# A change to a kernel

A Trainium2 kernel in raw Bass. Each change is traced through the code before it is run; then its result is given, and at the end why.

## The inputs

From the reference program:

~~~python
kernel_name = 'mk_adaln_d1_jaxref_r8_377d10'
_drawn_inputs = setup_inputs
def setup_inputs(seed: int=0):
    np.random.seed(seed)
    _w = jnp.asarray
    def _L0_attn_setup():
        import jax, jax.numpy as jnp
        import numpy as np
        B, T, C = (4, 512, 128)
        key = jax.random.key(seed)
        x = jax.random.normal(key, (B, T, C), dtype=jnp.float32)
        return {'x': x}
    _L0_attn_in = _L0_attn_setup()
    def _L0_ffn_setup():
        import jax, jax.numpy as jnp
        import numpy as np
        B, SEQ, D, E, F = (4, 128, 128, 8, 512)
        CAPACITY = 2
        key = jax.random.key(seed)
        ks = jax.random.split(key, 8)
        x = jax.random.normal(ks[0], (B, SEQ, D), jnp.float32)
        gate_weight = jax.random.normal(ks[1], (E, D), jnp.float32) * 0.006
        W1 = jax.random.normal(ks[2], (E, D, F), jnp.float32) * (1.0 / np.sqrt(D))
        b1 = jnp.zeros((E, F), jnp.float32)
        W2 = jax.random.normal(ks[3], (E, F, D), jnp.float32) * (1.0 / np.sqrt(F))
        b2 = jnp.zeros((E, D), jnp.float32)
        Ws1 = jax.random.normal(ks[4], (D, F), jnp.float32) * (1.0 / np.sqrt(D))
        bs1 = jnp.zeros((F,), jnp.float32)
        Ws2 = jax.random.normal(ks[5], (F, D), jnp.float32) * (1.0 / np.sqrt(F))
        bs2 = jnp.zeros((D,), jnp.float32)
        return {'x': x, 'gate_weight': gate_weight, 'W1': W1, 'b1': b1, 'W2': W2, 'b2': b2, 'Ws1': Ws1, 'bs1': bs1, 'Ws2': Ws2, 'bs2': bs2}
    _L0_ffn_in = _L0_ffn_setup()
    _L0_c = _w((lambda *s: np.random.randn(*s).astype(np.float32) * 0.05)(2, 128))
    _L0_wmod = _w((lambda *s: np.random.randn(*s).astype(np.float32) * 0.05)(128, 6 * 128) * 128 ** (-0.5))
    _d = {'L0_attn_x': _L0_attn_in['x'], 'L0_ffn_gate_weight': _L0_ffn_in['gate_weight'], 'L0_ffn_W1': _L0_ffn_in['W1'], 'L0_ffn_b1': _L0_ffn_in['b1'], 'L0_ffn_W2': _L0_ffn_in['W2'], 'L0_ffn_b2': _L0_ffn_in['b2'], 'L0_ffn_Ws1': _L0_ffn_in['Ws1'], 'L0_ffn_bs1': _L0_ffn_in['bs1'], 'L0_ffn_Ws2': _L0_ffn_in['Ws2'], 'L0_ffn_bs2': _L0_ffn_in['bs2'], 'L0_c': _L0_c, 'L0_wmod': _L0_wmod}
    _x0 = _d['L0_attn_x']
    _d['L0_attn_x'] = jax.random.normal(jax.random.fold_in(jax.random.key(seed), 1), (2, 2048, 128), dtype=_x0.dtype)
    del _x0
    return _d
def setup_inputs(seed=0):
    import zlib
    import numpy as np
    out = dict(_drawn_inputs(seed))
    spreads = {'L0_ffn_b1': (0.0, 2.0),
     'L0_ffn_b2': (0.0, 0.8),
     'L0_ffn_bs1': (0.0, 0.515),
     'L0_ffn_bs2': (0.0, 0.34)}
    factors = {}
    for name, (base, spread) in spreads.items():
        noise = np.random.default_rng([zlib.crc32(name.encode()), seed]).standard_normal(out[name].shape)
        drawn = base * np.exp(spread * noise) if base else spread * noise
        out[name] = jnp.asarray(drawn.astype(out[name].dtype))
    for name, factor in factors.items():
        out[name] = (out[name] * factor).astype(out[name].dtype)
    return out
~~~

## The kernel

This version passes the check below. Parts that the changes do not touch are left out, as marked.

~~~python
from contextlib import ExitStack
import numpy as np
import concourse.bass as bass
from concourse import mybir
ALU = mybir.AluOpType
ACT = mybir.ActivationFunctionType
F32 = mybir.dt.float32
F32R = mybir.dt.float32r
I32 = mybir.dt.int32
U32 = mybir.dt.uint32
F16 = mybir.dt.float16
AX_X = mybir.AxisListType.X
P = 128
D = 128
F = 512
E = 8
NC = F // P
S = 4096
SEQ = 2048
BLK = 512
NB = S // BLK
# ... lines 22 to 38 stand in the diff
XT_STEP = max(UNIT0 + NC * NB - 1 - TIE0, 7)
UNIT1 = TIE0 + XT_STEP + 1
GS0 = NC * NB
# ... lines 42 to 54 stand in the diff
    if UNIT1 <= s < UNIT1 + NC * NU:
# ... lines 56 to 62 stand in the diff
    def give(what, sem, value):
        free.append((uses[what][0], (sem, value)))
    for what, sem, value in (("cols", "v_cols", 1), ("mod", "v_mod", 1), ("gbc", "v_gbc", 1)):
# ... lines 66 to 102 stand in the diff
        elif s == TIE0 + 3:
            take("cum")
            give("cum", "v_dq", 1)
        elif s == TIE0 + 4:
            take("dq")
            give("dq", "a_dq", 1)
            uses["free"] = [mark for k, mark in free if k != 1 and mark]
            free = [f for f in free if f[0] == 1]
    uses["free1"] = [mark for k, mark in free if k == 1 and mark]
    return uses
def adaln_moe(nc, x, gw, w1, b1, w2, b2, ws1, bs1, ws2, bs2, c_in, wmod, consts, ucon, icon, inv, out):
    rows_dram = nc.dram_tensor("rows_scratch", [S + NPAD, ROW], F32, kind="Internal").ap()
    with ExitStack() as ctx:
        def sb(name, shape, dt=F32):
            return ctx.enter_context(nc.sbuf_tensor(name, shape, dt))
        def ps(name):
            return ctx.enter_context(nc.psum_tensor(name, [P, BLK], F32))
        M = {n: ctx.enter_context(nc.semaphore("s_" + n)) for n in SEMS}
# ... lines 121 to 127 stand in the diff
        OUT = sb("OUT", [P, 2, NT, P])
        HT = OUT
        R1 = sb("R1", [P, 8192])
# ... lines 131 to 137 stand in the diff
        ON16 = sb("ON16", [P, P], F16)
        TI = sb("TI", [P, 4], I32)
        IDENT, TRI, ONES = CST[:, 0:P], CST[:, P:2 * P], CST[:, 2 * P:3 * P]
        XG = R1[:, 0:XR * NT * ROW].rearrange("p (k t c) -> p k t c", k=XR, t=NT)
        YE = R1[:, 5280:6304].rearrange("p (k s) -> p k s", k=2)
        YO = R1[:, 6304:7328].rearrange("p (k t c) -> p k t c", k=2, t=NT)
        WS = sb("WS", [P, 2 * F])
        X = R1[:, 0:1536].rearrange("p (k t c) -> p k t c", k=3, t=NT)
        XN = R1[:, 1536:2560].rearrange("p (k t c) -> p k t c", k=2, t=NT)
# ... lines 147 to 153 stand in the diff
        H2F = R1[:, 7680:8192]
        TK = R1[:, 6272:7808].rearrange("p (k s) -> p k s", k=6)
        SC, EX, GT, EQ, CUMX, RK = (TK[:, i, :] for i in range(6))
        SEL = EX
        GBC = sb("GBC", [P, 2, D])
        UC = sb("UC", [P, NU + E + NT * NU + NT])
        IC = sb("IC", [P, BLK + 2], F16)
        UIOTA, E8 = UC[:, 0:NU], UC[:, NU:NU + E]
        SIG = UC[:, NU + E:NU + E + NT * NU]
        PADR = UC[:, NU + E + NT * NU:NU + E + NT * NU + NT]
        IOTA, DT = IC[:, 0:BLK], IC[:, BLK:BLK + 2]
        CMP = R1[:, 7808:7808 + NU * E].rearrange("p (u e) -> p u e", u=NU)
        OH = R1[:, 8000:8000 + NU * E].rearrange("p (u e) -> p u e", u=NU)
        EX8 = sb("EX8", [P, 6, E])
        EIDF = sb("EIDF", [P, NU])
        EIDI = sb("EIDI", [P, NU], I32)
        USED = sb("USED", [P, 1], I32)
        UTI = sb("UTI", [P, 2, E], I32)
        IDXB = sb("IDXB", [P, NU, NT], U32)
        STC = sb("STC", [P, 2])
        DQ = sb("DQ", [P, 2, P], F16)
        HM = INV[:, :, :].rearrange("p k s -> p (k s)").bitcast(F16).rearrange("p (k c s) -> p k c s", k=2, c=2)
        CNB = sb("CNB", [P, 4, NT])
        GJ = sb("GJ", [P, P])
        CB1, CB2 = sb("CB1", [P, 2, NC]), sb("CB2", [P, 3, 1])
        GTM, GT4 = sb("GTM", [P, NT, E]), sb("GT4", [P, 2, NT])
        SCT = R1[:, 5888:6144]
        RED = sb("RED", [P, 3, NB * NT])
        UB = [ps("U0"), ps("U1")]
# ... lines 183 to 189 stand in the diff
        SGN = SM[:, 14:18].rearrange("p (h k) -> p h k", h=2)
        MX = SM[:, 18:22].rearrange("p (h k) -> p h k", h=2)
        GG = SM[:, 22:26].rearrange("p (h k) -> p h k", h=2)
        OP = SM[:, 26:30].rearrange("p (h k) -> p h k", h=2)
# ... lines 194 to 198 left out
        ST = SM[:, 64:112].rearrange("p (k t s) -> p k t s", k=2, t=NT)
        MV = SM[:, 112:128].rearrange("p (k t s) -> p k t s", k=2, t=NT)
# ... lines 201 to 203 left out
        B1, B2, GWC = COL[:, 0:36], COL[:, 36:45], COL[:, 47:55]
        C1, SB2, GBV = OP[:, 1, :], MODv[:, 1, 0:2], GG[:, 1, :]
        LGv = LG[:, 0:256].rearrange("p (t e) -> p t e", e=E)
        EXv = EX.rearrange("p (t e) -> p t e", e=E)
        SCv = SC.rearrange("p (e t) -> p e t", e=E)
        T_I, C_I, M_I = TI[:, 0:1], TI[:, 1:2], TI[:, 2:3]
        NE, UT, UE, OFF = (EX8[:, i, :] for i in range(4))
        OUTF = OUT[:, :, :, :].rearrange("p k t c -> p (k t c)")
        BANK = bank_table()
# ... lines 213 to 219 stand in the diff
            return w[:, F + c * P:F + (c + 1) * P]
        def sync(eng):
            eng.dma_start(CST[:, :], consts).then_inc(M["ld_cst"], 16)
            eng.dma_start(UC[:, :], ucon).then_inc(M["ld_uc"], 16)
            eng.dma_start(IC[:, :], icon).then_inc(M["ld_uc"], 16)
            def load_x(b):
                if b >= 3:
                    eng.wait_ge(M["pe_t2"], b - 2)
                src = x[b * BLK:(b + 1) * BLK, :].rearrange("(t p) c -> p t c", p=P)
                eng.dma_start(X[:, b % 3, :, :], src).then_inc(M[f"ld_x{b % 3}"], 16)
            used = None
            def load_unit(v):
                k = v % WR
                with when(eng, v, used):
                    eng.wait_ge(M["v_eid"], 4)
                    if v >= WR:
                        eng.wait_ge(M["pe_up"], NC * (NB + v - WR) + NC)
                        eng.wait_ge(M["pe_dn"], NC * (NB + v - WR) + NC)
# ... lines 238 to 243 left out
            def load_inv(b):
                if b >= 2:
                    eng.wait_ge(M["v_mt"], b - 1)
# ... lines 247 to 256 left out
            eng.wait_ge(M["v_gbc"], 1)
            for n in range(2):
                eng.dma_start(rows_dram[n * S // 2:(n + 1) * S // 2, D + E:ROW].rearrange("(t p) c -> p t c", p=P),
                              GBC[:, n, :].unsqueeze(1).to_broadcast([P, S // 2 // P, D])).then_inc(M["st_gb"], 16)
            eng.wait_ge(M["v_zero"], 1)
            eng.dma_start(out[S:S + NPAD, :].rearrange("(t p) c -> p t c", p=P), OUT[:, 0, :, :]).then_inc(M["st_z"], 16)
            for t in range(NT):
                eng.dma_start(rows_dram[S + t * P:S + (t + 1) * P, :], OUTF[:, 0:ROW]).then_inc(M["st_z"], 16)
            for s in range(NSTEP):
                for b in range(NB):
                    if s - 4 * b == 3 and b + 3 < NB:
# ... lines 268 to 274 stand in the diff
                if s == TOPK_SLOT + 1:
                    eng.wait_ge(M["g_sct"], 1)
                    eng.dma_start(rows_dram[0:S, D:D + E].rearrange("(t p) e -> p t e", p=P),
                                  SCT.rearrange("p (t e) -> p t e", e=E)).then_inc(M["st_sc"], 16)
# ... lines 279 to 287 stand in the diff
                    eng.wait_ge(M["v_used"], 1)
                    used = eng.value_load(USED[0:1, 0:1], min_val=UMIN, max_val=NU)
                v, c = (s - UNIT1) // NC, (s - UNIT1) % NC
                if v >= 1 and c == 0 and v + WR - 1 < NU:
                    load_unit(v + WR - 1)
        def scalar(eng):
            b1r = b1.rearrange("e (c p) -> (e c) p", p=P)
            for dst, src in ((ROWS[0:32, :], b1r), (ROWS[32:36, :], bs1.rearrange("(c p) -> c p", p=P)),
                             (ROWS[36:44, :], b2), (ROWS[44:45, :], bs2.rearrange("(a p) -> a p", a=1)),
                             (ROWS[45:47, :], c_in), (ROWS[47:55, :], gw)):
                eng.dma_start(dst, src).then_inc(M["ld_rows"], 16)
            eng.dma_start(WMOD, wmod).then_inc(M["ld_wmod"], 16)
            eng.wait_ge(M["v_cols"], 1)
            eng.activation(SIL, COL[:, 45:47], ACT.Silu).then_inc(M["a_sil"], 1)
            used = None
            def gelu(g):
                u, c = g // NC, g % NC
                bias = B1[:, E * NC + c:E * NC + c + 1] if u < NB else CB1[:, (u - NB) % 2, c:c + 1]
                eng.wait_ge(M["pe_up"], g + 1)
                if g >= RING:
                    eng.wait_ge(M["pe_dn"], g - RING + 1)
                if u >= NB:
                    eng.wait_ge(M["v_cb1"], u - NB + 1)
                eng.activation(HF[:, g % RING, :], UB[g % 2][:, :], ACT.Gelu_apprx_tanh, bias=bias).then_inc(M["a_gelu"], 1)
            def head(b, h):
# ... lines 313 to 318 stand in the diff
                    for t in range(NT):
                        m = eng.activation(XN2[:, t, :], T3[:, t * P:(t + 1) * P], ACT.Identity,
                                           bias=RS[:, 1, 1, t:t + 1], scale=RS[:, 1, 0, t:t + 1])
                    m.then_inc(M["a_xn2"], 1)
                elif h == 10:
                    T4 = HB[BANK["t4", b][0]]
                    eng.wait_ge(M["pe_t4"], b + 1)
                    if b:
                        eng.wait_ge(M["v_h2l"], b)
                        eng.wait_ge(M["a_h2"], b)
                        eng.wait_ge(M["pe_t6"], b - 1)
# ... lines 330 to 340 stand in the diff
                        eng.wait_ge(M[f"st_ht{b % 2}"], 16 * (b // 2))
                    else:
# ... lines 343 to 372 stand in the diff
                    eng.wait_ge(M["pe_xt"], v + 1)
                    if v >= 2:
                        eng.wait_ge(M["pe_up"], NC * (NB + v - 2) + NC)
                    eng.activation(XT[:, k, :], RB[0][:, :], ACT.Copy).then_inc(M["a_xh"], 1)
            def ye(v):
                u = NB + v
                with when(eng, v, used):
                    eng.wait_ge(M["pe_dn"], NC * u + NC)
# ... lines 381 to 383 left out
                    eng.activation(YE[:, v % 2, :], YB[u % 2][:, :], ACT.Identity,
                                   bias=CB2[:, v % 3, :]).then_inc(M["a_ye"], 1)
            eng.wait_ge(M["ld_ws"], 32)
            eng.activation(W1h[:, :], WS[:, 0:F], ACT.Copy).then_inc(M["a_w"], 1)
            for s in range(NSTEP):
                g = on_step(s)
                if g is not None:
                    with when(eng, g // NC - NB, used):
                        gelu(g)
                for b in range(NB):
                    if 0 <= s - 4 * b < HEAD_STEPS:
                        head(b, s - 4 * b)
                if s == TOPK_SLOT:
                    eng.wait_ge(M["v_sub"], 1)
                    eng.activation(EX, EX, ACT.Exp).then_inc(M["a_exp"], 1)
# ... lines 399 to 407 stand in the diff
                    eng.activation(DQ[:, :, :].rearrange("p k q -> p (k q)"), bank[:, 0:256],
                                   ACT.Copy).then_inc(M["a_dq"], 1)
                if s == TIE0 + XT_STEP:
                    eng.wait_ge(M["v_used"], 1)
# ... lines 412 to 420 left out
        def vector(eng):
            seq = {"v_tk": 0, "v_st": 0, "v_ds": 0, "v_ix": 0}
            def step(name, ins):
                ins.then_inc(M[name], 1)
                seq[name] += 1
# ... lines 426 to 435 stand in the diff
            eng.tensor_scalar(SGN, MODv[:, :, 4:6], 0.0, 2.0, ALU.is_ge, ALU.mult).then_inc(M["v_mod"], 1)
            eng.wait_ge(M["v_mod"], 2)
            eng.tensor_scalar(SGN, SGN, 1.0, None, ALU.subtract).then_inc(M["v_mod"], 1)
            eng.wait_ge(M["v_mod"], 3)
            eng.tensor_tensor(MX, SGN, MODv[:, :, 4:6], ALU.mult).then_inc(M["v_mod"], 1)
            eng.tensor_scalar(OP, MODv[:, :, 2:4], 1.0, None, ALU.add).then_inc(M["v_mod"], 1)
            eng.wait_ge(M["v_mod"], 5)
            eng.scalar_tensor_tensor(GG, MX, 0.25, SGN, ALU.max, ALU.mult).then_inc(M["v_mod"], 1)
            eng.wait_ge(M["v_mod"], 6)
            eng.tensor_tensor(CA, GG[:, 0, :], OP[:, 0, :], ALU.mult).then_inc(M["v_mod"], 1)
            eng.tensor_tensor(CB, GG[:, 0, :], MODv[:, 0, 0:2], ALU.mult).then_inc(M["v_mod"], 1)
            eng.tensor_scalar(GBS, GG[:, 1, :], B2[:, 8:9], None, ALU.mult).then_inc(M["v_mod"], 1)
            eng.wait_ge(M["ld_cst"], 16)
            for n in range(2):
                eng.tensor_scalar(TMP[:, 0, n * P:(n + 1) * P], IDENT, GG[:, 1, n:n + 1], None,
                                  ALU.mult).then_inc(M["v_gbd"], 1)
            eng.wait_ge(M["pe_gbc"], 1)
            eng.tensor_copy(GBC[:, :, :].rearrange("p n c -> p (n c)"),
                            HB[BANK["gbc"][0]][:, 0:2 * P]).then_inc(M["v_gbc"], 1)
            eng.memset(OUT[:, 0:2, :, :], 0.0).then_inc(M["v_zero"], 1)
            used = None
            eids = {}
            def stats(b, k, src, done):
                if b:
                    eng.wait_ge(M["v_ag2" if k else "v_ag1"], b)
                for t in range(NT):
                    n = step("v_st", eng.bn_stats(ST[:, k, t, :], src[:, t, :]))
                if b:
                    if k == 0:
                        eng.wait_ge(M["v_xn"], b)
                    eng.wait_ge(M["g_rs2" if k else "g_rs1"], b)
                eng.wait_ge(M["v_st"], n)
                for t in range(NT):
                    m = eng.bn_aggr(MV[:, k, t, :], ST[:, k, t, :])
                m.then_inc(M[done], 1)
            def head(b, h):
# ... lines 472 to 476 left out
                elif h == 2:
                    eng.wait_ge(M["g_rs1"], b + 1)
                    eng.wait_ge(M["v_ag1"], b + 1)
                    if b >= 2:
                        eng.wait_ge(M["pe_t1"], b - 1)
                    for t in range(NT):
                        m = eng.tensor_scalar(XN[:, b % 2, t, :], xs[:, t, :], MV[:, 0, t, 0:1], RS[:, 0, 0, t:t + 1],
                                              ALU.subtract, ALU.mult)
                    m.then_inc(M["v_xn"], 1)
                elif h == 4:
                    T1, T2 = HB[BANK["t1", b][0]], HB[BANK["t2", b][0]]
                    init = 0.0 if b % 4 == 0 else CT[:, (b - 1) % 2, BLK - 1:BLK]
                    eng.wait_ge(M["pe_t1"], b + 1)
                    eng.wait_ge(M["ld_cst"], 16)
                    if b:
                        eng.wait_ge(M["v_ct"], b)
                        eng.wait_ge(M["v_mt"], b)
                    eng.tensor_tensor_scan(CT[:, b % 2, :], ONES[:, 0:1].to_broadcast([P, BLK]), T1[:, :], init,
                                           ALU.mult, ALU.add).then_inc(M["v_ct"], 1)
                    eng.wait_ge(M["v_ct"], b + 1)
                    eng.wait_ge(M[f"ld_inv{b % 2}"], 16 * (b // 2 + 1))
# ... lines 498 to 503 stand in the diff
                    eng.wait_ge(M["pe_t2"], b + 1)
                    eng.scalar_tensor_tensor(acc_block(b), T2[:, :], CB[:, n:n + 1], MT, ALU.add,
                                             ALU.add).then_inc(M["v_x2"], 1)
                elif h == 6:
                    eng.wait_ge(M["pe_t3"], b + 1)
                    stats(b, 1, HB[BANK["t3", b][0]][:, :].rearrange("p (t c) -> p t c", t=NT), "v_ag2")
                elif h == 11:
# ... lines 511 to 523 stand in the diff
                eng.wait_ge(M["a_exp"], 1)
                n = step("v_tk", eng.tensor_reduce(RED[:, 1, :], EXv, AX_X, ALU.add))
                eng.wait_ge(M["v_tk"], n)
                n = step("v_tk", eng.reciprocal(RED[:, 2, :], RED[:, 1, :]))
                eng.wait_ge(M["v_tk"], n)
                eng.tensor_tensor(SCv.rearrange("p e t -> p t e"), EXv,
                                  RED[:, 2, :].unsqueeze(2).to_broadcast([P, NB * NT, E]),
# ... lines 531 to 535 left out
            def count(i):
                eng.wait_ge(M["v_cand"], i + 1)
                eng.tensor_scalar(GT, SC, C_I.bitcast(F32), None, ALU.is_ge, ALU.add,
                                  accum_out=CNT[:, i % 2:i % 2 + 1]).then_inc(M["v_cnt"], 1)
            def bit(i):
                eng.wait_ge(M["pe_sum"], i + 1)
                eng.wait_ge(M["v_tk"], seq["v_tk"])
                n = step("v_tk", eng.tensor_scalar(M_I, LG[:, 256 + i % 2:257 + i % 2], float(TOPK),
# ... lines 544 to 551 left out
            def ties(s):
                TF = T_I.bitcast(F32)
                ones = ONES[:, 0:1].to_broadcast([P, 256])
                if s == 0:
                    eng.wait_ge(M["v_tk"], seq["v_tk"])
                    eng.wait_ge(M["v_cnt"], len(BITS))
                    eng.tensor_scalar(GT, SC, TF, None, ALU.is_gt, ALU.add,
                                      accum_out=CNT[:, 0:1]).then_inc(M["v_mask"], 1)
# ... lines 560 to 565 stand in the diff
                    eng.wait_ge(M["v_tie"], 1)
                    eng.tensor_tensor(RK, CUMX, bank[:, 256:512], ALU.subtract).then_inc(M["v_tie"], 1)
                    eng.wait_ge(M["v_tie"], 2)
                    eng.tensor_tensor(RK, RK, bank[:, 0:256], ALU.add).then_inc(M["v_tie"], 1)
                elif s == 2:
# ... lines 571 to 574 left out
                    eng.tensor_tensor(TIE[:, :], SEL, GT, ALU.add).then_inc(M["v_sel"], 1)
                elif s == 3:
                    bank = HB[BANK["cum"][0]]
                    TOT, CUM = bank[:, 0:256], bank[:, 256:512]
                    eng.wait_ge(M["pe_cum"], 1)
                    n = step("v_ds", eng.tensor_reduce(NE, TOT.rearrange("p (e t) -> p e t", e=E), AX_X, ALU.add))
                    eng.wait_ge(M["v_ds"], n)
                    c = step("v_ds", eng.tensor_tensor_scan(CUMX, ones, TOT, 0.0, ALU.mult, ALU.add))
                    n = step("v_ds", eng.tensor_scalar(UTI[:, 0, :], NE, 1.0, float(BLK - 1), ALU.mult, ALU.add))
# ... lines 584 to 604 left out
                    eng.tensor_tensor(EQ, GT, CUM, ALU.add).then_inc(M["v_dq"], 1)
                    eng.wait_ge(M["v_dq"], 1)
                    eng.tensor_tensor(CUMX[:, 1:256], EQ[:, 1:256], EQ[:, 0:255], ALU.subtract).then_inc(M["v_dq"], 1)
                    eng.tensor_copy(CUMX[:, 0:1], EQ[:, 0:1]).then_inc(M["v_dq"], 1)
                elif s == 4:
                    bank = HB[BANK["dq"][0]]
                    eng.wait_ge(M["pe_dq"], 1)
# ... lines 612 to 617 left out
                    eng.tensor_reduce(EIDF[:, :], CMP[:, :, :], AX_X, ALU.add).then_inc(M["v_eid"], 1)
# ... lines 619 to 643 left out
            def idx_count(v):
                bank = RB[2]
                c0, c1, c2, c3 = (CNB[:, i, :] for i in range(4))
                ix = 4 * v
                with when(eng, v, used):
# ... lines 649 to 651 left out
                    for s in range(NT):
# ... lines 653 to 655 left out
                        eng.tensor_scalar(GJ[:, :], bank[:, s * P:(s + 1) * P], SIG[:, i:i + 1], None, ALU.is_le,
                                          ALU.add, accum_out=c0[:, s:s + 1]).then_inc(M["v_ix"], 1)
                    eng.wait_ge(M["v_ix"], 6 * v + 4)
                    eng.tensor_tensor(c1, c0, LG[:, 0:NT], ALU.add).then_inc(M["v_gread"], 1)
                    eng.wait_ge(M["v_gread"], v + 1)
                    eng.tensor_tensor(c2, PADR, c1, ALU.subtract).then_inc(M["v_ix"], 1)
# ... lines 662 to 664 left out
                    eng.tensor_tensor(IDXB[:, v, :], c1, c3, ALU.add).then_inc(M["v_idx"], 1)
            def biases(v):
                k = v % 2
                with when(eng, v, used):
                    eng.wait_ge(M["v_eid"], 4)
                    if v >= 2:
                        eng.wait_ge(M["a_gelu"], NC * (NB + v - 2) + NC)
# ... lines 672 to 674 left out
                    if v >= 3:
                        eng.wait_ge(M["a_ye"], v - 2)
                    eng.tensor_copy(CB2[:, v % 3, :], B2[:, bass.ds(r, 1)]).then_inc(M["v_cb2"], 1)
            def yo(v):
                k, r = v % 2, v % XR
                with when(eng, v, used):
# ... lines 681 to 690 left out
                    eng.tensor_reduce(GT4[:, k, :], GTM[:, :, :], AX_X, ALU.add).then_inc(M["v_gt"], 1)
# ... lines 692 to 695 left out
                    for t in range(NT):
                        m = eng.scalar_tensor_tensor(YO[:, k, t, :], RB[1][:, t * P:(t + 1) * P], GT4[:, k, t:t + 1],
                                                     XG[:, r, t, D + E:ROW], ALU.mult, ALU.mult)
                    m.then_inc(M["v_yo"], 1)
            eng.wait_ge(M["a_w"], 1)
            eng.tensor_tensor(W1l[:, :], WS[:, 0:F], W1h[:, :].bitcast(F32), ALU.subtract).then_inc(M["v_wl"], 1)
            for s in range(NSTEP):
                for b in range(NB):
                    if 0 <= s - 4 * b < HEAD_STEPS:
                        head(b, s - 4 * b)
                if s == TOPK_SLOT:
                    softmax(0)
                if s == TOPK_SLOT + 1:
# ... lines 709 to 714 stand in the diff
                    bit(BIT_AT[2 * s + 1])
                if s == TIE0 + XT_STEP:
                    eng.wait_ge(M["v_used"], 1)
# ... lines 718 to 730 left out
        def gpsimd(eng):
            eng.wait_ge(M["ld_cst"], 16)
            eng.tensor_copy(TR16[:, :], TRI).then_inc(M["g_tr"], 1)
            eng.memset(ON16[:, :], 1.0).then_inc(M["g_tr"], 1)
            eng.memset(NHALF, -0.5).then_inc(M["g_half"], 1)
            used = None
            def rstd(b, k):
                eng.wait_ge(M["v_ag2" if k else "v_ag1"], b + 1)
                if k and b:
                    eng.wait_ge(M["a_xn2"], b)
                elif b:
                    eng.wait_ge(M["v_xn"], b)
                if b:
                    eng.wait_ge(M["g_rs2" if k else "g_rs1"], b)
                eng.tensor_scalar(VE[:, k, :], MV[:, k, :, 1], 1.0, EPS, ALU.mult, ALU.add).then_inc(M["g_ve2" if k else "g_ve1"], 1)
                if k:
                    eng.tensor_scalar(NM[:, k, :], MV[:, k, :, 0], -1.0, 0.0, ALU.mult, ALU.add).then_inc(M["g_nm"], 1)
                eng.wait_ge(M["g_ve2" if k else "g_ve1"], b + 1)
                eng.wait_ge(M["g_half"], 1)
                if not k:
                    eng.tensor_tensor(RS[:, k, 0, :], VE[:, k, :], NHALF, ALU.pow).then_inc(M["g_rs1"], 1)
                    return
                eng.tensor_tensor(RS[:, k, 0, :], VE[:, k, :], NHALF, ALU.pow).then_inc(M["g_rs"], 1)
                eng.wait_ge(M["g_rs"], b + 1)
                eng.wait_ge(M["g_nm"], b + 1)
                eng.tensor_tensor(RS[:, k, 1, :], NM[:, k, :], RS[:, k, 0, :], ALU.mult).then_inc(M["g_rs2"], 1)
# ... lines 757 to 772 left out
            def scatter(v):
                with when(eng, v, used):
# ... lines 775 to 780 left out
                    for s in range(NT):
                        eng.indirect_dma_start(
                            out, bass.IndirectOffsetOnAxis(ap=IDXB[:, v, s:s + 1], axis=0), YO[:, v % 2, s, :], None,
                            compute_op=ALU.add, bounds_check=S + NPAD - 1,
                            oob_is_err=True).then_inc(M[f"st_sc{v % 2}"], 16)
            for s in range(NSTEP):
# ... lines 787 to 789 left out
                    elif s - 4 * b == 6:
                        rstd(b, 1)
                if s == TOPK_SLOT + 1:
# ... lines 793 to 804 stand in the diff
                    gather(1)
                elif s == TIE0 + 7:
                    gather(2)
# ... lines 808 to 819 left out
        def tensor(eng):
            used = None
            def bank_free(what):
                k, mark = BANK[what]
                if mark:
                    eng.wait_ge(M[mark[0]], mark[1])
                return HB[k]
            def transposes(bank, src):
                for t in range(NT):
                    m = eng.transpose(bank[:, t * P:(t + 1) * P], src(t), IDENT)
                return m
            eng.wait_ge(M["ld_cst"], 16)
            eng.wait_ge(M["ld_rows"], 96)
            eng.transpose(HB[BANK["cols"][0]][:, 0:55], ROWS[0:55, :], IDENT[0:55, 0:55]).then_inc(M["pe_cols"], 1)
            eng.wait_ge(M["a_sil"], 1)
# ... lines 835 to 838 left out
            m.then_inc(M["pe_mod"], 1)
            eng.wait_ge(M["v_gbd"], 2)
            eng.matmul(HB[BANK["gbc"][0]][:, 0:2 * P], ONES, TMP[:, 0, 0:2 * P], start=True,
                       stop=True).then_inc(M["pe_gbc"], 1)
            def up(g):
                u, c = g // NC, g % NC
                bank = UB[g % 2]
                if g >= 2:
                    eng.wait_ge(M["a_gelu"], g - 1)
                if u < NB:
                    hs, ls = H2h[:, u * BLK:(u + 1) * BLK], H2l[:, u * BLK:(u + 1) * BLK]
                    eng.wait_ge(M["a_h2"], u + 1)
                    eng.wait_ge(M["v_h2l"], u + 1)
                    eng.wait_ge(M["a_w"], 1)
                    eng.wait_ge(M["v_wl"], 1)
                    eng.matmul(bank[:, :], W1h[:, c * P:(c + 1) * P], hs, start=True, stop=False)
                    eng.matmul(bank[:, :], W1h[:, c * P:(c + 1) * P], ls, start=False, stop=False)
                    eng.matmul(bank[:, :], W1l[:, c * P:(c + 1) * P], hs, start=False, stop=True).then_inc(M["pe_up"], 1)
# ... lines 857 to 859 left out
                eng.wait_ge(M["a_xh"], v + 1)
                eng.wait_ge(M[f"ld_wu{k}"], 32 * (v // WR + 1))
                eng.matmul(bank[:, :], WU[:, k, c * P:(c + 1) * P], XT[:, v % 2, :], start=True,
                           stop=True).then_inc(M["pe_up"], 1)
            def down(g):
                u, c = g // NC, g % NC
                bank = YB[u % 2]
                eng.wait_ge(M["a_gelu"], g + 1)
                if u < NB:
                    eng.wait_ge(M["ld_ws"], 32)
# ... lines 870 to 882 stand in the diff
            def head(b, h):
                if h == 3:
                    eng.wait_ge(M["v_xn"], b + 1)
                    T1 = bank_free(("t1", b))
                    transposes(T1, lambda t: XN[:, b % 2, t, :]).then_inc(M["pe_t1"], 1)
                    eng.wait_ge(M[f"ld_x{b % 3}"], 16 * (b // 3 + 1))
                    T2 = bank_free(("t2", b))
                    transposes(T2, lambda t: X[:, b % 3, t, :]).then_inc(M["pe_t2"], 1)
# ... lines 891 to 929 stand in the diff
                    eng.matmul(LG[:, 260:261], ON16[:, :], CNT[:, 0:1], start=True, stop=True)
                    bank = bank_free("tie")
                    eng.matmul(bank[:, 0:256], TR16[:, :], TIE[:, :], start=True, stop=True)
                    eng.matmul(bank[:, 256:512], ON16[:, :], TIE[:, :], start=True, stop=True).then_inc(M["pe_tie"], 1)
                elif s == 3:
                    eng.wait_ge(M["v_sel"], 1)
                    bank = bank_free("cum")
                    eng.matmul(bank[:, 0:256], ON16[:, :], TIE[:, :], start=True, stop=True)
                    eng.matmul(bank[:, 256:512], TR16[:, :], TIE[:, :], start=True, stop=True).then_inc(M["pe_cum"], 1)
                elif s == 4:
                    eng.wait_ge(M["v_dq"], 3)
                    bank = bank_free("dq")
                    for h in range(2):
                        eng.transpose(bank[:, h * P:(h + 1) * P], CUMX[:, h * P:(h + 1) * P], IDENT)
                    for h in range(2):
                        m = eng.transpose(bank[:, (2 + h) * P:(3 + h) * P], GT[:, h * P:(h + 1) * P], IDENT)
                    m.then_inc(M["pe_dq"], 1)
# ... lines 947 to 951 left out
            def idx_mm(v):
                bank = RB[2]
                with when(eng, v, used):
# ... lines 955 to 957 left out
                    else:
                        eng.wait_ge(M["a_dq"], 1)
# ... lines 960 to 969 left out
            def xt(v):
                with when(eng, v, used):
                    eng.wait_ge(M[f"ld_xg{v % XR}"], 64 * (v // XR + 1))
                    if v:
                        eng.wait_ge(M["a_xh"], v)
# ... lines 975 to 977 left out
                    transposes(RB[0], lambda t: XG[:, v % XR, t, 0:D]).then_inc(M["pe_xt"], 1)
            def yt(v):
                with when(eng, v, used):
                    eng.wait_ge(M["a_ye"], v + 1)
# ... lines 982 to 986 left out
                    transposes(RB[1], lambda t: YE[:, v % 2, t * P:(t + 1) * P]).then_inc(M["pe_yt"], 1)
# ... lines 988 to 1066 left out
~~~

## The check

Each version is built for the chip and then run in the instruction-level simulator with its race detector on. The run must end, and the outputs must be finite and agree with the reference within bounds. A version can fail by a data race, a semaphore race, a deadlock, NaN or inf, wrong values, a read of memory that it has not written, or a refusal by the build. The simulator fills memory that was never written with NaN and refuses most reads of bytes that still belong to an earlier tile.

## Change 1, to the kernel above

~~~diff
--- before.py
+++ after.py
@@ -22,17 +22,17 @@
 NT = BLK // P
 TOPK = 2 * S
 EPS = 1e-5
-HEAD_STEPS = 16
-UNIT0 = 44
+HEAD_STEPS = 15
+UNIT0 = 28
 RING = 6
 NU = 2 * NB + E - 1
 ROW = D + E + D
 NPAD = BLK
 XR = 5
 WR = 4
-PACE = 6
+PACE = 4
 UMIN = TOPK // BLK
-TOPK_SLOT = 4 * (NB - 1) + HEAD_STEPS
+TOPK_SLOT = 4 * (NB - 1) + 13
 BITS = list(range(29, -1, -1))
 BIT_AT = {2 * (TOPK_SLOT + 2) + i * PACE // 4: i for i in range(len(BITS))}
 TIE0 = max(BIT_AT) // 2 + 1
@@ -42,13 +42,13 @@
 NSTEP = UNIT1 + NC * (NU + 4)
 SEMS = """ld_cst ld_uc ld_rows ld_x0 ld_x1 ld_x2 ld_wmod ld_ws ld_wu0 ld_wu1 ld_wu2 ld_wu3 ld_inv0 ld_inv1 st_gb st_z st_ht0 st_ht1 st_sc
 st_out0 st_out1 ld_xg0 ld_xg1 ld_xg2 ld_xg3 ld_xg4 st_sc0 st_sc1
-pe_cols pe_mod pe_gbc pe_t1 pe_t2 pe_t3 pe_t4 pe_t6 pe_lr pe_lg pe_up pe_dn pe_out pe_sum pe_tie pe_cum pe_dq
+pe_cols pe_mod pe_gbc pe_t1 pe_t2 pe_t3 pe_t4 pe_t6 pe_lg pe_up pe_dn pe_out pe_sum pe_tie pe_cum pe_dq
 pe_idx pe_xt pe_yt
-a_sil a_w a_xn2 a_h2f a_h2 a_ht a_lr a_gelu a_sh a_out a_exp a_dq a_xh a_ye
-v_cols v_gw v_mod v_gbd v_gbc v_zero v_wl v_st v_ag1 v_ag2 v_xn v_ct v_mt v_x2 v_h2l
+a_sil a_w a_xn2 a_h2f a_h2 a_ht a_gelu a_sh a_x2 a_exp a_dq a_xh a_ye
+v_cols v_mod v_gbd v_gbc v_zero v_wl v_st v_ag1 v_ag2 v_xn v_ct v_mt v_x2 v_h2l v_out
 v_tk v_sub v_sc v_cnt v_cand v_mask v_tie v_sel v_ds v_dq v_stc v_eid v_oh v_used v_hm v_idx v_ix v_gread
 v_cb1 v_cb2 v_gt v_yo
-g_tr g_half g_ve1 g_ve2 g_rs g_nm g_rs1 g_rs2 g_sh g_sct""".split()
+g_tr g_half g_ve1 g_ve2 g_rs g_nm g_rs1 g_rs2 g_sct""".split()
 def on_step(s):
     if UNIT0 <= s < UNIT0 + GS0:
         return s - UNIT0
@@ -56,7 +56,7 @@
         return s - UNIT1 + GS0
     return None
 def bank_table():
-    free = [(k, None) for k in range(5)]
+    free = [(k, None) for k in range(3)]
     uses = {}
     def take(what):
         uses[what] = free.pop(0)
@@ -66,37 +66,32 @@
         take(what)
         give(what, sem, value)
     for s in range(UNIT1 + 8):
-        if s == UNIT0:
-            uses["Y0"], uses["Y1"] = (next(f for f in free if f[0] == k) for k in (3, 4))
-            free = [f for f in free if f[0] < 3]
+        for b in range(NB):
+            h = s - 4 * b
+            if h == 4:
+                give(("t1", b), "v_ct", b + 1)
+                give(("t2", b), "v_x2", b + 1)
+            elif h == 8:
+                give(("t3", b), "a_xn2", b + 1)
+            elif h == 10:
+                give(("t4", b), "a_h2f", b + 1)
+            elif h == 14:
+                give(("t6", b), "a_ht", b + 1)
         for b in range(NB):
             h = s - 4 * b
             if h == 3:
                 take(("t1", b))
                 take(("t2", b))
-            elif h == 4:
-                give(("t1", b), "v_ct", b + 1)
-                give(("t2", b), "v_x2", b + 1)
             elif h == 5:
                 take(("t3", b))
-            elif h == 8:
-                give(("t3", b), "a_xn2", b + 1)
             elif h == 9:
                 take(("t4", b))
-            elif h == 10:
-                give(("t4", b), "a_h2f", b + 1)
-            elif h == 12:
+            elif h == 13:
                 take(("t6", b))
-            elif h == 13:
-                give(("t6", b), "a_ht", b + 1)
-            elif h == 14:
-                take(("t5", b))
-            elif h == 15:
-                give(("t5", b), "a_lr", b + 1)
         g = on_step(s - 6)
         if g is not None and g < GS0 and g % NC == NC - 1:
             take(("out", g // NC))
-            give(("out", g // NC), "a_out", g // NC + 1)
+            give(("out", g // NC), "v_out", g // NC + 1)
         if s == TIE0 + 1:
             take("tie")
             give("tie", "v_tie", 3)
@@ -121,7 +116,9 @@
         W1h, W1l = sb("W1h", [P, F], F32R), sb("W1l", [P, F], F32R)
         WU = sb("WU", [P, WR, 2 * F])
         H2h, H2l = sb("H2h", [P, S], F32R), sb("H2l", [P, S], F32R)
-        ACC = sb("ACC", [P, S])
+        ACC = sb("ACC", [P, 2, BLK])
+        X2 = sb("X2", [P, NB, BLK])
+        SHO = sb("SHO", [P, 2, BLK])
         HF = sb("HF", [P, RING, BLK])
         XT = sb("XT", [P, 2, BLK])
         TMP = sb("TMP", [P, 2, BLK])
@@ -131,7 +128,6 @@
         CST = sb("CST", [P, 3 * P])
         COL = sb("COL", [P, 64])
         SM = sb("SM", [P, 192])
-        GWh, GWl = sb("GWh", [P, E], F32R), sb("GWl", [P, E], F32R)
         CNT = sb("CNT", [P, 2], F16)
         TR16 = sb("TR16", [P, P], F16)
         TIE = sb("TIE", [P, 256], F16)
@@ -147,7 +143,6 @@
         XN2 = R1[:, 2560:3072].rearrange("p (t c) -> p t c", t=NT)
         WMOD = R1[:, 5120:5888]
         ROWS = R1[0:64, 5888:6016]
-        LR = R1[0:E, 5120:5632]
         CT = R1[:, 6144:7168].rearrange("p (k s) -> p k s", k=2)
         MT = R1[:, 7168:7680]
         INV = sb("INV", [P, 2, BLK])
@@ -183,7 +178,7 @@
         YB = [ps("Y0"), ps("Y1")]
         RB = [ps("R0"), ps("R1b"), ps("R2")]
         LG = ps("LG")
-        HB = RB + YB
+        HB = RB
         SIL = SM[:, 0:2]
         MOD = SM[:, 2:14]
         MODv = MOD.rearrange("p (h k) -> p h k", h=2)
@@ -213,7 +208,7 @@
         def when(eng, v, used):
             return eng.If(used > v) if v >= UMIN else ExitStack()
         def acc_block(b):
-            return ACC[:, b * BLK:(b + 1) * BLK]
+            return ACC[:, b % 2, :]
         def down_weights(g):
             u, c = g // NC, g % NC
             w = WS if u < NB else WU[:, (u - NB) % WR, :]
@@ -268,7 +263,7 @@
                         load_x(b + 3)
                     elif s - 4 * b == 4 and b + 2 < NB:
                         load_inv(b + 2)
-                    elif s - 4 * b == 13:
+                    elif s - 4 * b == 14:
                         eng.wait_ge(M["a_ht"], b + 1)
                         eng.dma_start(rows_dram[b * BLK:(b + 1) * BLK, 0:D].rearrange("(t p) c -> p t c", p=P),
                                       HT[:, b % 2, :, :]).then_inc(M[f"st_ht{b % 2}"], 16)
@@ -279,9 +274,10 @@
                 g = on_step(s - 6)
                 if g is not None and g < GS0 and g % NC == NC - 1:
                     b = g // NC
-                    eng.wait_ge(M["a_out"], b + 1)
+                    eng.wait_ge(M["v_out"], b + 1)
                     dst = out[b * BLK:(b + 1) * BLK, :].rearrange("(t p) c -> p t c", p=P)
-                    eng.dma_start(dst, OUT[:, b % 2, :, :]).then_inc(M[f"st_out{b % 2}"], 16)
+                    eng.dma_start(dst, SHO[:, b % 2, :].rearrange("p (t c) -> p t c",
+                                                                  t=NT)).then_inc(M[f"st_out{b % 2}"], 16)
                 if s == TIE0 + 5:
                     for i in range(WR):
                         load_unit(i)
@@ -313,6 +309,8 @@
                 n = b // 4
                 if h == 8:
                     T3 = HB[BANK["t3", b][0]]
+                    eng.wait_ge(M["pe_t3"], b + 1)
+                    eng.activation(X2[:, b, :], T3[:, :], ACT.Copy).then_inc(M["a_x2"], 1)
                     eng.wait_ge(M["g_rs2"], b + 1)
                     if b:
                         eng.wait_ge(M["pe_t4"], b)
@@ -330,11 +328,12 @@
                     eng.wait_ge(M["v_mod"], 9)
                     if b:
                         eng.wait_ge(M["pe_t6"], b)
+                        eng.wait_ge(M["pe_lg"], b)
                     eng.activation(H2F, T4[:, :], ACT.Identity, bias=SB2[:, n:n + 1],
                                    scale=C1[:, n:n + 1]).then_inc(M["a_h2f"], 1)
                     eng.wait_ge(M["a_h2f"], b + 1)
                     eng.activation(H2h[:, b * BLK:(b + 1) * BLK], H2F, ACT.Copy).then_inc(M["a_h2"], 1)
-                elif h == 13:
+                elif h == 14:
                     T6 = HB[BANK["t6", b][0]]
                     eng.wait_ge(M["pe_t6"], b + 1)
                     if b >= 2:
@@ -343,30 +342,14 @@
                         eng.wait_ge(M["st_z"], 80)
                     eng.activation(HT[:, b % 2, :, :].rearrange("p t c -> p (t c)"), T6[:, :],
                                    ACT.Copy).then_inc(M["a_ht"], 1)
-                elif h == 15:
-                    T5 = HB[BANK["t5", b][0]]
-                    eng.wait_ge(M["pe_lr"], b + 1)
-                    if b:
-                        eng.wait_ge(M["pe_lg"], b)
-                    eng.wait_ge(M["v_mod"], 1)
-                    eng.activation(LR, T5[0:E, :], ACT.Copy).then_inc(M["a_lr"], 1)
             def finish_shared(b):
                 n = b // 4
                 eng.wait_ge(M["pe_dn"], NC * (b + 1))
                 if b >= 2:
-                    eng.wait_ge(M["g_sh"], b - 1)
+                    eng.wait_ge(M["pe_out"], b - 1)
                 eng.wait_ge(M["v_gbc"], 1)
                 eng.activation(TMP[:, b % 2, :], YB[b % 2][:, :], ACT.Identity, bias=GBS[:, n:n + 1],
                                scale=GBV[:, n:n + 1]).then_inc(M["a_sh"], 1)
-            def close(b):
-                bank = HB[BANK["out", b][0]]
-                eng.wait_ge(M["pe_out"], b + 1)
-                if b >= 2:
-                    eng.wait_ge(M[f"st_out{b % 2}"], 16 * (b // 2))
-                else:
-                    eng.wait_ge(M[f"st_ht{b % 2}"], 16 * (NB // 2))
-                eng.activation(OUT[:, b % 2, :, :].rearrange("p t c -> p (t c)"), bank[:, :],
-                               ACT.Copy).then_inc(M["a_out"], 1)
             def copy_x(v):
                 k = v % 2
                 with when(eng, v, used):
@@ -399,9 +382,6 @@
                 g = on_step(s - 4)
                 if g is not None and g < GS0 and g % NC == NC - 1:
                     finish_shared(g // NC)
-                g = on_step(s - 6)
-                if g is not None and g < GS0 and g % NC == NC - 1:
-                    close(g // NC)
                 if s == TIE0 + 4:
                     bank = HB[BANK["dq"][0]]
                     eng.wait_ge(M["v_stc"], 1)
@@ -426,10 +406,6 @@
                 return seq[name]
             eng.wait_ge(M["pe_cols"], 1)
             eng.tensor_copy(COL[:, 0:55], HB[BANK["cols"][0]][:, 0:55]).then_inc(M["v_cols"], 1)
-            eng.wait_ge(M["v_cols"], 1)
-            eng.tensor_copy(GWh[:, :], GWC).then_inc(M["v_gw"], 1)
-            eng.wait_ge(M["v_gw"], 1)
-            eng.tensor_tensor(GWl[:, :], GWC, GWh[:, :].bitcast(F32), ALU.subtract).then_inc(M["v_gw"], 1)
             eng.wait_ge(M["pe_mod"], 1)
             eng.tensor_copy(MOD, HB[BANK["mod"][0]][:, 0:12]).then_inc(M["v_mod"], 1)
             eng.wait_ge(M["v_mod"], 1)
@@ -498,6 +474,8 @@
                     eng.wait_ge(M["v_mod"], 9)
                     if b:
                         eng.wait_ge(M["v_x2"], b)
+                    if b >= 2:
+                        eng.wait_ge(M["pe_t3"], b - 1)
                     eng.scalar_tensor_tensor(MT, CT[:, b % 2, :], CA[:, n:n + 1], INV[:, b % 2, :], ALU.mult,
                                              ALU.mult).then_inc(M["v_mt"], 1)
                     eng.wait_ge(M["v_mt"], b + 1)
@@ -511,13 +489,19 @@
                     eng.wait_ge(M["a_h2"], b + 1)
                     eng.tensor_tensor(H2l[:, b * BLK:(b + 1) * BLK], H2F, H2h[:, b * BLK:(b + 1) * BLK].bitcast(F32),
                                       ALU.subtract).then_inc(M["v_h2l"], 1)
+            def close(b):
+                bank = HB[BANK["out", b][0]]
+                eng.wait_ge(M["pe_out"], b + 1)
+                eng.wait_ge(M["a_x2"], b + 1)
+                if b >= 2:
+                    eng.wait_ge(M[f"st_out{b % 2}"], 16 * (b // 2))
+                eng.tensor_tensor(SHO[:, b % 2, :], bank[:, :], X2[:, b, :], ALU.add).then_inc(M["v_out"], 1)
             def softmax(part):
                 if part == 0:
                     eng.wait_ge(M["pe_lg"], NB)
                     n = step("v_tk", eng.tensor_reduce(RED[:, 0, :], LGv, AX_X, ALU.max))
                     eng.wait_ge(M["v_tk"], n)
                     eng.wait_ge(M["pe_t4"], NB)
-                    eng.wait_ge(M["pe_t6"], NB)
                     eng.tensor_tensor(EXv, LGv, RED[:, 0, :].unsqueeze(2).to_broadcast([P, NB * NT, E]),
                                       ALU.subtract).then_inc(M["v_sub"], 1)
                     return
@@ -560,6 +544,7 @@
                     eng.tensor_scalar(TIE[:, :], SC, TF, None, ALU.is_equal).then_inc(M["v_mask"], 1)
                 elif s == 1:
                     bank = HB[BANK["tie"][0]]
+                    eng.wait_ge(M["pe_t6"], NB)
                     eng.wait_ge(M["pe_tie"], 1)
                     n = step("v_tk", eng.tensor_scalar(KR, LG[:, 260:261], -1.0, float(TOPK), ALU.mult, ALU.add))
                     eng.tensor_tensor_scan(CUMX, ones, bank[:, 256:512], 0.0, ALU.mult, ALU.add).then_inc(M["v_tie"], 1)
@@ -709,6 +694,9 @@
                     softmax(1)
                 if 2 * s in BIT_AT:
                     bit(BIT_AT[2 * s])
+                g = on_step(s - 6)
+                if g is not None and g < GS0 and g % NC == NC - 1:
+                    close(g // NC)
                 if 0 <= s - TIE0 <= XT_STEP:
                     ties(s - TIE0)
                 if 2 * s + 1 in BIT_AT:
@@ -793,12 +781,6 @@
                     eng.wait_ge(M["v_sc"], 1)
                     eng.tensor_copy(SCT.rearrange("p (t e) -> p t e", e=E),
                                     SCv.rearrange("p e t -> p t e")).then_inc(M["g_sct"], 1)
-                g = on_step(s - 4)
-                if g is not None and g < GS0 and g % NC == NC - 1:
-                    b = g // NC
-                    eng.wait_ge(M["a_sh"], b + 1)
-                    eng.wait_ge(M["pe_t3"], b + 1)
-                    eng.tensor_tensor(acc_block(b), acc_block(b), TMP[:, b % 2, :], ALU.add).then_inc(M["g_sh"], 1)
                 if s == TIE0 + 4:
                     gather(0)
                 elif s == TIE0 + 6:
@@ -870,13 +852,9 @@
                 else:
                     eng.wait_ge(M[f"ld_wu{(u - NB) % WR}"], 32 * ((u - NB) // WR + 1))
                 if c == 0:
-                    if u < 2:
-                        mark = BANK[f"Y{u}"][1]
-                        if mark:
-                            eng.wait_ge(M[mark[0]], mark[1])
-                    elif u - 2 < NB:
+                    if 0 <= u - 2 < NB:
                         eng.wait_ge(M["a_sh"], u - 1)
-                    else:
+                    elif u - 2 >= NB:
                         eng.wait_ge(M["a_ye"], u - 2 - NB + 1)
                 eng.matmul(bank[:, :], down_weights(g), HF[:, g % RING, :], start=c == 0,
                            stop=c == NC - 1).then_inc(M["pe_dn"], 1)
@@ -891,39 +869,31 @@
                 elif h == 5:
                     eng.wait_ge(M["v_x2"], b + 1)
                     T3 = bank_free(("t3", b))
-                    transposes(T3, lambda t: ACC[:, b * BLK + t * P:b * BLK + (t + 1) * P]).then_inc(M["pe_t3"], 1)
+                    transposes(T3, lambda t: ACC[:, b % 2, t * P:(t + 1) * P]).then_inc(M["pe_t3"], 1)
                 elif h == 9:
                     eng.wait_ge(M["a_xn2"], b + 1)
                     T4 = bank_free(("t4", b))
                     transposes(T4, lambda t: XN2[:, t, :]).then_inc(M["pe_t4"], 1)
                 elif h == 12:
                     eng.wait_ge(M["a_h2f"], b + 1)
+                    eng.wait_ge(M["v_cols"], 1)
+                    for t in range(NT):
+                        j = (b * NT + t) * E
+                        m = eng.matmul(LG[:, j:j + E], H2F[:, t * P:(t + 1) * P], GWC, start=True, stop=True)
+                    m.then_inc(M["pe_lg"], 1)
+                elif h == 13:
+                    eng.wait_ge(M["a_h2f"], b + 1)
                     T6 = bank_free(("t6", b))
                     transposes(T6, lambda t: H2F[:, t * P:(t + 1) * P]).then_inc(M["pe_t6"], 1)
-                elif h == 14:
-                    hs, ls = H2h[:, b * BLK:(b + 1) * BLK], H2l[:, b * BLK:(b + 1) * BLK]
-                    eng.wait_ge(M["a_h2"], b + 1)
-                    eng.wait_ge(M["v_h2l"], b + 1)
-                    eng.wait_ge(M["v_gw"], 2)
-                    T5 = bank_free(("t5", b))
-                    eng.matmul(T5[0:E, :], GWh[:, :], hs, start=True, stop=False)
-                    eng.matmul(T5[0:E, :], GWh[:, :], ls, start=False, stop=False)
-                    eng.matmul(T5[0:E, :], GWl[:, :], hs, start=False, stop=True).then_inc(M["pe_lr"], 1)
-                elif h == 15:
-                    eng.wait_ge(M["a_lr"], b + 1)
-                    for t in range(NT):
-                        j = (b * NT + t) * E
-                        m = eng.transpose(LG[:, j:j + E], LR[:, t * P:(t + 1) * P], IDENT[0:E, 0:E])
-                    m.then_inc(M["pe_lg"], 1)
             def bit(i):
                 eng.wait_ge(M["v_cnt"], i + 1)
                 eng.wait_ge(M["g_tr"], 2)
                 eng.matmul(LG[:, 256 + i % 2:257 + i % 2], ON16[:, :], CNT[:, i % 2:i % 2 + 1], start=True,
                            stop=True).then_inc(M["pe_sum"], 1)
             def close(b):
-                eng.wait_ge(M["g_sh"], b + 1)
+                eng.wait_ge(M["a_sh"], b + 1)
                 bank = bank_free(("out", b))
-                transposes(bank, lambda t: ACC[:, b * BLK + t * P:b * BLK + (t + 1) * P]).then_inc(M["pe_out"], 1)
+                transposes(bank, lambda t: TMP[:, b % 2, t * P:(t + 1) * P]).then_inc(M["pe_out"], 1)
             def ties(s):
                 if s == 1:
                     eng.wait_ge(M["v_mask"], 2)
~~~

### Trace

1. The diff in order.
 - Constants: HEAD_STEPS 15, UNIT0 28, PACE 4, TOPK_SLOT 41.
 - Semaphores: pe_lr, a_lr, a_out, v_gw, g_sh go; a_x2 and v_out come.
 - `bank_table`: three HB banks, gives before takes, t5 gone, t6 at 13/14, out marked by v_out.
 - SBUF: ACC becomes two slots; X2 and SHO are new; GWh, GWl and LR go. HB = RB.
 - Sync: HT store at h 14; output stored from SHO.
 - ScalarE: X2 copy from T3 at h 8, a pe_lg wait at h 10, HT at h 14; LR and close go.
 - VectorE: GWh/GWl go, a pe_t3 wait at h 4, close comes, the pe_t6 wait moves from softmax to ties(1).
 - GpSimd: ACC addition goes.
 - TensorE: Y marks go, ACC slots, direct logits at h 12, T6 at 13, close transposes TMP.

2. Constants. BIT_AT keys run 86 + i, i = 0..29, so the last is 115 and TIE0 = 58. XT_STEP = max(28+32-1-58, 7) = 7 and UNIT1 = 66. The last pe_lg is at 28+12 = step 40 and softmax(0) runs at 41. The shared units occupy steps 28..59, so they now overlap heads, which last until step 42.

3. Does the three-bank table run dry? At s≡3 (mod 4), t1 and t2 are taken while t3 of the previous block is held: three. At s≡0 those are given. At s≡1, t3, t4 and t6 are taken: three. At s≡2, t4 and t6 are given. Out(b) is taken at s = 37+4b and given in that step; at 37 only t4(7) and t6(6) are held beside it, at 41 only t6(7). Tie at 59, out(6) and cum at 61, dq at 62 rotate through returned banks. Out(7) at 65 finds bank 1, the one kept by `free = [f for f in free if f[0] == 1]`. The table builds.

4. Could the overlap of heads and units deadlock? Marks taken at s≡1 come from ScalarE and VectorE work of earlier steps, as do those at s≡3. ScalarE h 10 of block b (step 4b+10) needs pe_t6 b, issued at 4b+9, and pe_lg b, at 4b+8. `gelu(g)` needs pe_up of its own step; `up(g)` needs only a_gelu g-1 and h2 of a block finished earlier (block 0 ends at step 14, up starts at 28). VectorE close(b) at 37+4b needs pe_out b+1, which needs a_sh b+1 from ScalarE step 35+4b. The order inside TensorE's step loop is left out; a bit placed before or after its close needs only counts issued before VectorE's close. No cycle appears in printed lines.

5. ACC slots. For b = 2, VectorE waits `eng.wait_ge(M["pe_t3"], b - 1)`, value 1: block 0's transposes are done before slot 0 is rewritten. For b = 7 it waits 6, covering block 5. That reuse is ordered.

6. The new T3 read. VectorE at h 6 waits `eng.wait_ge(M["pe_t3"], b + 1)` and then runs four `bn_stats` over `HB[BANK["t3", b][0]]`, counted by v_st, before the aggregation. ScalarE at h 8 now does
 `eng.wait_ge(M["pe_t3"], b + 1)`
 `eng.activation(X2[:, b, :], T3[:, :], ACT.Copy).then_inc(M["a_x2"], 1)`
 and only afterwards `eng.wait_ge(M["g_rs2"], b + 1)`. Is anything ordering the copy against the statistics? Step numbers are not barriers; each engine has its own stream.
 For b = 0, ScalarE's earlier work is the weight copies and silu; none waits on v_st or v_ag2. Both engines are released by the same pe_t3 value 1. For b = 3, ScalarE's preceding items are h 14 of block 1 and h 10 of block 2, at step 18; they wait v_h2l 2 and pe_t4 3, nothing about block 3's statistics. For b = 7 the predecessors are gelus and h 10 of block 6, likewise unrelated.
 The old first reader on ScalarE came after g_rs2, which rests on v_ag2 b+1 and therefore on the statistics. The new copy stands in front of that wait.

7. Do two reads count? The Trainium skill's PSUM page says any two different engines on one bank and quadrant at once collide, ScalarE read with VectorE read included, and that colliding readers mostly get wrong data. Both reads cover all 128 partitions and the same 2 KiB bank. The kernel elsewhere orders this kind of pair: before ScalarE copies the dq bank at TIE0+4 it takes `eng.wait_ge(M["v_stc"], 1)`, though DQ comes only from the bank. The T3 pair has no such wait, so it is an unordered bank conflict.

8. X2 and SHO. close(b) waits pe_out b+1 and a_x2 b+1, so X2 is written first. SHO slot reuse waits `st_out{b % 2}` at 16·(b//2): b = 2 waits 16, b = 7 waits 48. T3 is token-major, as is the transposed TMP, so the sum is correct. `tensor_tensor` takes one PSUM input and one SBUF input, which is legal.

9. TMP. ScalarE writes slot b%2 after pe_out b-1 for b ≥ 2, so block b-2's transposes are finished. For b = 0 the old gbc operand in TMP slot 0 was read before v_gbc 1. The Y banks: u = 0, 1 start untouched because HB no longer contains them; u = 2..9 wait a_sh u-1, which is the reader of the same bank.

10. H2F and the moved wait. H2F is R1[7680:8192]. Of the TK slices only RK (7552..7808) overlaps it, and RK is first written in ties(1), after `eng.wait_ge(M["pe_t6"], NB)`. EX at 6528..6784 lies on CT only. At h 10, H2F is rewritten after pe_t6 b, pe_lg b, v_h2l b and a_h2 b, covering every reader.

11. Logits. Stationary H2F[:, 128 tokens], moving GWC [128, 8], output [128, 8] in LG: fp32 on both sides, and v_cols covers COL. Each start=True group is one matmul, so the cleared bits lose nothing.

12. Space: the net growth is 8 KiB per partition from ACC, X2 and SHO, less 64 bytes. The visible buffers come to roughly 150 KiB, far from 208 KiB.

13. Weighing. Banks, rings and values trace through. The one open place is T3: ScalarE's copy and VectorE's `bn_stats` are released by the same semaphore with no order between them already in block 0, long before any output. The remaining doubt is whether the detector reports read against read; the v_stc wait in the passing code suggests such pairs matter. The forecast is a PSUM bank conflict, reported as a data race.

Verdict before the run: it fails with a data race (chance of passing: 21 in 100).

### Result

The version failed with a data race.

~~~text
PsumBankConflict: PSUM bank conflict (core 0): Activation READ(R2) and the earlier DVE READ(R2) both use PSUM bank 6, partitions 0-31, and nothing orders them: the earlier instruction is DVE instruction #42 and engine Activation is only synchronized with DVE instructions through #30.
Prior Instruction I-1641 : DVE BNStats out=[dt.float32@SM_set+106:[[192, 128], [1, 6]]] in=[dt.float32@R2_set+384:[[512, 128], [1, 128]]]  update:S[s_v_st]++1
Current Instruction I-584 : ACT Activation wait:S[s_pe_t3]>=1 out=[dt.float32@X2_set:[[4096, 128], [1, 512]]] in=[dt.float32@R2_set:[[512, 128], [1, 512]], 0, 1, 0] func=ActivationFunctionType.Copy  update:S[s_a_x2]++1
~~~

## Trying a fix

Steps 6 and 7 found it: ACT's X2 copy, waiting only for `s_pe_t3`>=1, conflicts on R2, bank 6, with DVE BNStats #42, while ACT knows DVE through #30. The repair can put the statistics first; the existing `g_rs2` wait, which rests on `v_ag2`, already carries that order.

~~~diff
--- before.py
+++ after.py
@@ -311,6 +311,6 @@
                     T3 = HB[BANK["t3", b][0]]
                     eng.wait_ge(M["pe_t3"], b + 1)
+                    eng.wait_ge(M["g_rs2"], b + 1)
                     eng.activation(X2[:, b, :], T3[:, :], ACT.Copy).then_inc(M["a_x2"], 1)
-                    eng.wait_ge(M["g_rs2"], b + 1)
                     if b:
                         eng.wait_ge(M["pe_t4"], b)
~~~

`g_rs2` at b + 1 follows `v_ag2` at b + 1, whose `bn_aggr` follows all four counted `bn_stats`, so the copy can no longer meet them. ScalarE already took this wait before the XN2 activations, so no new cycle or space arises, and `a_xn2` still releases T3 after both uses. The risk is a second fault hidden by this early one, in the tighter bank rotation or in an omitted line; a pass is more likely than not. Chance of passing: 77 in 100.

The patched version passed the check.

The run confirms the swap, not tried on a chip. The swap cures the fault, as the statistics now precede the copy on every path. The copy also waits for GpSimd's `rstd` arithmetic, more than the bank needs, so its overlap with that arithmetic is given up; its overlap with the statistics was the fault itself. A wait on `v_ag2` at `b + 1` before the copy would be the narrower place to mend. X2, SHO and the three-bank table stay.

## Why change 1 failed

The deciding rule is that two engines' accesses to one PSUM bank and quadrant must be ordered, reads included. It comes from the Trainium skill's PSUM page, and the check enforces it.

Before the change, ScalarE's only T3 reads, those of the XN2 activations, followed `eng.wait_ge(M["g_rs2"], b + 1)`.

On a chip. The harm arises where the two reads overlap in time: overlapping reads raise `PSUM_COLLISION`, with readers mostly getting wrong data. This kernel on a chip: not run.

The trace in hindsight. Step 6 decided it and holds. The result settles step 13's doubt, since read against read is reported. The patched version's pass bears out the order through `g_rs2`.

False: step 4, "`up(g)` needs only a_gelu g-1 and h2 of a block": `up` also waits `a_w` 1 and `v_wl` 1. Its account of `gelu` leaves out the `pe_dn` wait from g = 6.

False: step 10, "EX at 6528..6784 lies on CT only": YO at 6304..7328 covers it too.

Step 7's use of `v_stc` as a parallel rested on left-out lines, which hold what raises it. Step 4 named an unprinted step order. Step 6's "weight copies" on ScalarE are one copy, of `W1h`, and its list for b = 7 leaves out h 14 of block 5 and `finish_shared(0)`; none of these waits on block 7's statistics, so its conclusion stands.

To carry over. When a change adds a PSUM access on one engine, check that something orders it against every other engine's access to the same bank and quadrant, reads included, and that the ordering wait stands before whichever of the two accesses comes second.
